# A change to a kernel

A Trainium2 kernel in raw Bass. Each change is traced through the code before it is run; then its result is given, and at the end why.

## The inputs

From the reference program:

~~~python
kernel_name = 'mk_cond_resid_d2_seqx_r4_b7c9f4'
_drawn_inputs = setup_inputs
def setup_inputs(seed: int=0):
    np.random.seed(seed)
    _w = jnp.asarray
    def _rec_inputs():
        import jax
        import jax.numpy as jnp
        _rk = jax.random.key(seed)
        x = -0.000125 + 0.9999 * jax.random.normal(jax.random.fold_in(_rk, 1), (32, 256, 256), jnp.float32)
        _lenS = 256 - jax.random.randint(jax.random.fold_in(_rk, 7), (32,), 0, max(1, 256 // 4) + 1, jnp.int32)
        _lenS2 = 256 - jax.random.randint(jax.random.fold_in(_rk, 8), (32,), 0, max(1, 256 // 4) + 1, jnp.int32)
        cond_1024 = 0.00782532 + 1.00527 * jax.random.normal(jax.random.fold_in(_rk, 11), (32, 256), jnp.float32)
        return (x, cond_1024)
    x, cond_1024 = _rec_inputs()
    def _L0_cond_setup():
        import jax, jax.numpy as jnp
        import numpy as np
        INV_SQRT2 = 0.7071067811865476
        key = jax.random.key(seed)
        k1, k2, k3, k4 = jax.random.split(key, 4)
        B, N, d = (8, 1024, 256)
        scale = 1.0 / np.sqrt(d)
        return {'v': jax.random.normal(k1, (B, N, d), dtype=jnp.float32), 'q_pool': jax.random.normal(k2, (B, d), dtype=jnp.float32), 'W1': jax.random.normal(k3, (d, d), dtype=jnp.float32) * scale, 'b1': jnp.zeros((d,), dtype=jnp.float32), 'W2': jax.random.normal(k4, (d, d), dtype=jnp.float32) * scale, 'b2': jnp.zeros((d,), dtype=jnp.float32)}
    _L0_cond_all = _L0_cond_setup()
    _L0_cond_in = {k: v for k, v in _L0_cond_all.items() if k in ('W1', 'b1', 'W2', 'b2')}
    del _L0_cond_all
    def _L1_cond_setup():
        import jax, jax.numpy as jnp
        import numpy as np
        N, T, D, H = (64, 128, 256, 256)
        key = jax.random.key(seed)
        k1, k2, k3, k4 = jax.random.split(key, 4)
        x = jax.random.normal(k1, (N, T, D), dtype=jnp.float32)
        h0 = jax.random.normal(k2, (N, H), dtype=jnp.float32)
        Wx = jax.random.normal(k3, (D, H), dtype=jnp.float32) / np.sqrt(D)
        Wh = jax.random.normal(k4, (H, H), dtype=jnp.float32) / np.sqrt(H)
        b = jnp.zeros((H,), dtype=jnp.float32)
        return {'x': x, 'h0': h0, 'Wx': Wx, 'Wh': Wh, 'b': b}
    _L1_cond_all = _L1_cond_setup()
    _L1_cond_in = {k: v for k, v in _L1_cond_all.items() if k in ('Wx', 'Wh', 'b')}
    del _L1_cond_all
    return {'x': x, 'cond_1024': cond_1024, 'L0_cond_W1': _L0_cond_in['W1'], 'L0_cond_b1': _L0_cond_in['b1'], 'L0_cond_W2': _L0_cond_in['W2'], 'L0_cond_b2': _L0_cond_in['b2'], 'L1_cond_Wx': _L1_cond_in['Wx'], 'L1_cond_Wh': _L1_cond_in['Wh'], 'L1_cond_b': _L1_cond_in['b']}
def setup_inputs(seed=0):
    import zlib
    import numpy as np
    out = dict(_drawn_inputs(seed))
    spreads = {'L0_cond_b1': (0.0, 0.8), 'L0_cond_b2': (0.0, 0.8), 'L1_cond_b': (0.0, 0.475)}
    factors = {}
    for name, (base, spread) in spreads.items():
        noise = np.random.default_rng([zlib.crc32(name.encode()), seed]).standard_normal(out[name].shape)
        drawn = base * np.exp(spread * noise) if base else spread * noise
        out[name] = jnp.asarray(drawn.astype(out[name].dtype))
    for name, factor in factors.items():
        out[name] = (out[name] * factor).astype(out[name].dtype)
    return out
~~~

## The kernel

This version passes the check below.

~~~python
from contextlib import ExitStack
import concourse.bass as bass
from concourse import mybir
F32 = mybir.dt.float32
BF16 = mybir.dt.bfloat16
ALU = mybir.AluOpType
ACT = mybir.ActivationFunctionType
P = 128
DMA = 16
def build(nc, x, w1_cond, w2, wx, wh, out):
    CHUNKS, HALVES, N = x.shape[1:]
    D = HALVES * P
    B = w1_cond.shape[2] - D - 3
    CS = N // B
    T = CHUNKS * CS
    assert (B, D, T, CS) == (32, 256, 256, 16)
    TURN, PART = 8, 4
    TURNS = T // TURN
    with ExitStack() as ctx:
        def sb(name, shape, dt=F32):
            return ctx.enter_context(nc.sbuf_tensor(name, shape, dt))
        def sem(name):
            return ctx.enter_context(nc.semaphore(name))
        w1_t = sb("w1_t", [P, HALVES, D + B + 3])
        cond_t = w1_t[:, :, D:D + B]
        w2_t = sb("w2_t", [P, HALVES, D])
        wx_sb = sb("wx_sb", [P, HALVES, D])
        wh_sb = sb("wh_sb", [P, HALVES, D])
        half_b = sb("half_b", [P, HALVES, 2])
        ones = sb("ones", [P, P], BF16)
        table_t = sb("table_t", [P, 1])
        z = sb("z", [P, HALVES, B])
        tanh_z = sb("tanh_z", [P, HALVES, B])
        tanh_z2 = sb("tanh_z2", [P, HALVES, B])
        silu2 = sb("silu2", [P, HALVES, B])
        g_t = sb("g_t", [P, HALVES, B])
        x1 = sb("x1", [P, CHUNKS, HALVES, N])
        x_ring = sb("x_ring", [P, HALVES, TURN * B])
        h_ring = sb("h_ring", [P, HALVES, TURN * B])
        bank = [[[ctx.enter_context(nc.psum_tensor(f"bank_{q}{e}{m}", [P, 512], F32)) for m in range(HALVES)]
                 for e in range(2)] for q in range(2)]
        z_ps = [[bank[1][layer][m][:, 256:256 + B] for m in range(HALVES)] for layer in range(2)]
        def z_of(s, m):
            cols = s % PART // 2 * B
            return bank[s // PART][s % 2][m][:, cols:cols + B]
        w1_loaded = [sem(f"w1_loaded_{k}") for k in range(HALVES)]
        w2_loaded = sem("w2_loaded")
        wx_loaded = sem("wx_loaded")
        wh_loaded = sem("wh_loaded")
        x_first_loaded = sem("x_first_loaded")
        x_loaded = [sem(f"x_loaded_{c}") for c in range(CHUNKS)]
        ones_ready = sem("ones_ready")
        half_b_ready = sem("half_b_ready")
        z1_product = sem("z1_product")
        z2_product = sem("z2_product")
        z_ready = sem("z_ready")
        tanh_z1_ready = sem("tanh_z1_ready")
        tanh_z2_ready = sem("tanh_z2_ready")
        silu_ready = sem("silu_ready")
        g_ready = sem("g_ready")
        first_input_ready = sem("first_input_ready")
        input_ready = [sem(f"input_ready_{q}") for q in range(2)]
        z_whole = [sem(f"z_whole_{m}") for m in range(HALVES)]
        h_ready = [[sem(f"h_ready_{s}{m}") for m in range(HALVES)] for s in range(TURN)]
        x1_ready = sem("x1_ready")
        out_ready = sem("out_ready")
        out_stored = sem("out_stored")
        STORES = [(c, 0, CS, (c + 1) * CS // 2) for c in range(CHUNKS - 1)]
        STORES += [(CHUNKS - 1, 0, 8, T // 2 - 4), (CHUNKS - 1, 8, 4, T // 2 - 2), (CHUNKS - 1, 12, 2, T // 2 - 1),
                   (CHUNKS - 1, 14, 1, T // 2), (CHUNKS - 1, 15, 1, T // 2 + 1)]
        FIRST = TURN * B
        block = ctx.enter_context(nc.Block())
        @block.sync
        def _(sp):
            sp.dma_start(w1_t[:, 0, :], w1_cond[:, 0, :]).then_inc(w1_loaded[0], DMA)
            sp.dma_start(w2_t[:], w2).then_inc(w2_loaded, DMA)
            sp.dma_start(x1[:, 0, :, 0:FIRST], x[:, 0, :, 0:FIRST]).then_inc(x_first_loaded, DMA)
            sp.dma_start(wx_sb[:], wx).then_inc(wx_loaded, DMA)
            sp.dma_start(wh_sb[:], wh).then_inc(wh_loaded, DMA)
            sp.dma_start(x1[:, 0, :, FIRST:N], x[:, 0, :, FIRST:N]).then_inc(x_loaded[0], DMA)
            sp.wait_ge(h_ready[5][1], 1)
            for c in range(1, CHUNKS):
                sp.dma_start(x1[:, c, :, :], x[:, c, :, :]).then_inc(x_loaded[c], DMA)
            for c, first, steps, count in STORES:
                sp.wait_ge(out_ready, count)
                cols = slice(first * B, (first + steps) * B)
                sp.dma_start(out[:, c, :, cols], x1[:, c, :, cols]).then_inc(out_stored, DMA)
            sp.wait_ge(out_stored, DMA * len(STORES))
        @block.scalar
        def _(act):
            act.dma_start(w1_t[:, 1, :], w1_cond[:, 1, :]).then_inc(w1_loaded[1], DMA)
            act.wait_ge(ones_ready, 1)
            nc.scalar.activation(table_t[:], ones[:, 0:1], ACT.Tanh)
            act.wait_ge(half_b_ready, 1)
            for m in range(HALVES):
                act.wait_ge(z1_product, m + 1)
                nc.scalar.activation(tanh_z[:, m, :], z_ps[0][m], ACT.Tanh, bias=half_b[:, m, 0:1],
                                     scale=0.5).then_inc(tanh_z1_ready, 1)
                nc.scalar.activation(z[:, m, :], z_ps[0][m], ACT.Identity, bias=w1_t[:, m, D + B:D + B + 1])\
                    .then_inc(z_ready, 1)
            for m in range(HALVES):
                act.wait_ge(z2_product, m + 1)
                nc.scalar.activation(tanh_z2[:, m, :], z_ps[1][m], ACT.Tanh, bias=half_b[:, m, 1:2],
                                     scale=0.25).then_inc(tanh_z2_ready, 1)
            for t in range(T):
                s = t % TURN
                for m in range(HALVES):
                    act.wait_ge(z_whole[m], t + 1)
                    nc.scalar.activation(h_ring[:, m, s * B:(s + 1) * B], z_of(s, m), ACT.Tanh,
                                         bias=w1_t[:, m, D + B + 2:D + B + 3]).then_inc(h_ready[s][m], 1)
        @block.tensor
        def _(pe):
            def by_columns(out, weights, moving, start=False, stop=False):
                for q in range(0, P, 32):
                    done = nc.tensor.matmul(out[q:q + 32], weights[:, q:q + 32], moving,
                                            start=start, stop=stop, skip_group_check=True)
                return done
            def warm_up(n, into):
                for _ in range(n):
                    by_columns(into[:, 256:256 + P], ones[:], ones[:], start=True, stop=True)
            def gate_product(layer, k, m, w_t, operand):
                return by_columns(z_ps[layer][m], w_t[:, k, m * P:(m + 1) * P], operand[:, k, :],
                                  start=(k == 0), stop=(k == HALVES - 1))
            def lay_input(part, e, k, m, opens):
                moving = x_ring[:, k, part * PART * B:(part + 1) * PART * B]\
                    .rearrange("p (s e b) -> p s e b", e=2, b=B)[:, :, e, :]
                into = bank[part][e][m][:, 0:2 * B].rearrange("p (s b) -> p s b", b=B)
                return by_columns(into, wx_sb[:, k, m * P:(m + 1) * P], moving, start=opens)
            def recur(s, k, m, h, start=False):
                return by_columns(z_of(s, m), wh_sb[:, k, m * P:(m + 1) * P], h, start=start, stop=(k == HALVES - 1))
            pe.wait_ge(ones_ready, 1)
            warm_up(22, bank[0][1][0])
            for m in range(HALVES):
                for k in range(HALVES):
                    if m == 0:
                        pe.wait_ge(w1_loaded[k], DMA)
                    done = gate_product(0, k, m, w1_t, cond_t)
                done.then_inc(z1_product, 1)
            warm_up(6, bank[0][1][0])
            pe.wait_ge(w2_loaded, DMA)
            for k in range(HALVES):
                pe.wait_ge(silu_ready, k + 1)
                for m in range(HALVES):
                    done = gate_product(1, k, m, w2_t, silu2)
                    if k == HALVES - 1:
                        done.then_inc(z2_product, 1)
                warm_up(3, bank[0][1][0])
            pe.wait_ge(wh_loaded, DMA)
            for m in range(HALVES):
                for k in range(HALVES):
                    recur(0, k, m, cond_t[:, k, :], start=(k == 0))
            pe.wait_ge(wx_loaded, DMA)
            for m in range(HALVES):
                for k in range(HALVES):
                    if m == 0:
                        pe.wait_ge(first_input_ready, k + 1)
                    done = lay_input(0, 0, k, m, opens=False)
                done.then_inc(z_whole[m], 1)
            pe.wait_ge(first_input_ready, 3)
            for k in range(HALVES):
                for m in range(HALVES):
                    lay_input(0, 1, k, m, opens=(k == 0))
            with nc.Fori(1, TURNS + 1, engines=bass.OrderedEngineSet([pe.engine]), head_slot={pe.engine: 0}) as turn:
                for s in range(TURN):
                    part = 1 - s // PART
                    if s % PART == 0:
                        pe.wait_ge(input_ready[part], turn)
                    for m in range(HALVES):
                        lay_input(part, s % PART // 2, s % 2, m, opens=(s % 2 == 0))
                    for k in range(HALVES):
                        pe.wait_ge(h_ready[s][k], turn)
                        for m in range(HALVES):
                            done = recur((s + 1) % TURN, k, m, h_ring[:, k, s * B:(s + 1) * B])
                            if k == HALVES - 1:
                                done.then_inc(z_whole[m], 1)
        @block.vector
        def _(dve):
            def steps_of(turn, part):
                first = (turn * TURN + part * PART) % CS * B
                return turn * TURN // CS, slice(first, first + PART * B)
            def scale(turn, part, in_place):
                c, cols = steps_of(turn, part)
                raw = x1[:, c, :, cols].rearrange("p k (s b) -> p k s b", b=B)
                ring = x_ring[:, :, part * PART * B:(part + 1) * PART * B].rearrange("p k (s b) -> p k s b", b=B)
                return nc.vector.tensor_tensor(raw if in_place else ring, raw,
                                               g_t[:].unsqueeze(2).to_broadcast([P, HALVES, PART, B]), ALU.mult)
            def scale_first(e, k):
                raw, ring = (a[:, k, 0:PART * B].rearrange("p k (s e b) -> p k s e b", e=2, b=B)[:, :, :, e, :]
                             for a in (x1[:, 0], x_ring))
                halves = raw.shape[1]
                nc.vector.tensor_tensor(ring, raw, g_t[:, k, :].unsqueeze(2).to_broadcast([P, halves, 2, B]), ALU.mult)\
                    .then_inc(first_input_ready, 1)
            def add_out(t, steps=2):
                c, cols = t // CS, slice(t % CS * B, (t % CS + steps) * B)
                s = t % TURN
                nc.vector.tensor_tensor(x1[:, c, :, cols], x1[:, c, :, cols], h_ring[:, :, s * B:(s + steps) * B],
                                        ALU.add).then_inc(out_ready, 1)
            nc.vector.memset(ones[:], 1.0).then_inc(ones_ready, 1)
            for k in range(HALVES):
                dve.wait_ge(w1_loaded[k], DMA)
            nc.vector.tensor_scalar(half_b[:], w1_t[:, :, D + B:D + B + 2], 0.5, None, ALU.mult)\
                .then_inc(half_b_ready, 1)
            for m in range(HALVES):
                dve.wait_ge(z_ready, m + 1)
                dve.wait_ge(tanh_z1_ready, m + 1)
                nc.vector.scalar_tensor_tensor(out=silu2[:, m, :], in0=tanh_z[:, m, :], scalar=1.0, in1=z[:, m, :],
                                               op0=ALU.add, op1=ALU.mult).then_inc(silu_ready, 1)
            dve.wait_ge(x_first_loaded, DMA)
            for m in range(HALVES):
                dve.wait_ge(tanh_z2_ready, m + 1)
                nc.vector.tensor_scalar(g_t[:, m, :], tanh_z2[:, m, :], 0.5, 2.5, ALU.mult, ALU.add)\
                    .then_inc(g_ready, 1)
                dve.wait_ge(g_ready, m + 1)
                scale_first(0, slice(m, m + 1))
            scale_first(1, slice(0, HALVES))
            scale(0, 1, in_place=False).then_inc(input_ready[1], 1)
            dve.wait_ge(first_input_ready, 3)
            scale(0, 0, in_place=True).then_inc(x1_ready, 1)
            dve.wait_ge(input_ready[1], 1)
            scale(0, 1, in_place=True).then_inc(x1_ready, 1)
            for turn in range(TURNS):
                for pair in range(TURN // 2):
                    t = turn * TURN + 2 * pair
                    if turn == 0 and pair % 2 == 0:
                        dve.wait_ge(x1_ready, pair // 2 + 1)
                    if t == T - 2:
                        dve.wait_ge(h_ready[TURN - 2][1], TURNS)
                        add_out(t, steps=1)
                        dve.wait_ge(h_ready[TURN - 1][0], TURNS)
                        dve.wait_ge(h_ready[TURN - 1][1], TURNS)
                        add_out(t + 1, steps=1)
                        break
                    dve.wait_ge(h_ready[2 * pair + 1][1], turn + 1)
                    add_out(t)
                    part = pair // 2
                    if turn + 1 < TURNS:
                        if pair == 0:
                            dve.wait_ge(x_loaded[(turn + 1) * TURN // CS], DMA)
                        if pair % 2 == 0:
                            scale(turn + 1, part, in_place=False).then_inc(input_ready[part], 1)
                        else:
                            dve.wait_ge(input_ready[part], turn + 1 + part)
                            scale(turn + 1, part, in_place=True)
                    elif pair == 0:
                        nc.vector.memset(x_ring[:, :, 0:PART * B], 0.0).then_inc(input_ready[0], 1)
def kernel(**inputs):
    import numpy as np
    import concourse.bacc as bacc
    from concourse.bass_utils import run_bass_kernel_spmd
    def halves_apart(a):
        return np.asarray(a).reshape(2, P, -1).transpose(1, 0, 2)
    steps, features = inputs["x"].shape[1:]
    x = np.transpose(inputs["x"], (2, 1, 0)).reshape(2, P, steps // 16, -1)
    biases = np.stack([inputs["L0_cond_b1"], inputs["L0_cond_b2"], inputs["L1_cond_b"]], axis=1)
    w1_cond = np.concatenate([np.transpose(inputs["L0_cond_W1"]), np.transpose(inputs["cond_1024"]), biases], axis=1)
    laid = {
        "x": x.transpose(1, 2, 0, 3),
        "w1_cond": halves_apart(w1_cond),
        "w2": halves_apart(np.transpose(inputs["L0_cond_W2"])),
        "wx": halves_apart(inputs["L1_cond_Wx"]),
        "wh": halves_apart(inputs["L1_cond_Wh"]),
    }
    nc = bacc.Bacc("TRN2", target_bir_lowering=False, num_devices=1)
    arrays, args = {}, []
    for name, a in laid.items():
        a = np.ascontiguousarray(a)
        arrays[f"in_{name}"] = a
        args.append(nc.dram_tensor(f"in_{name}", a.shape, mybir.dt.from_np(a.dtype), kind="ExternalInput").ap())
    args.append(nc.dram_tensor("out_dram", laid["x"].shape, F32, kind="ExternalOutput").ap())
    build(nc, *args)
    r = run_bass_kernel_spmd(nc, [arrays], core_ids=[0])
    made = r.results[0]["out_dram"].transpose(2, 0, 1, 3).reshape(features, steps, -1)
    return np.ascontiguousarray(np.transpose(made, (2, 1, 0)))
~~~

## The check

Each version is built for the chip and then run in the instruction-level simulator with its race detector on. The run must end, and the outputs must be finite and agree with the reference within bounds. A version can fail by a data race, a semaphore race, a deadlock, NaN or inf, wrong values, a read of memory that it has not written, or a refusal by the build. The simulator fills memory that was never written with NaN and refuses most reads of bytes that still belong to an earlier tile.

## Change 1, to the kernel above

~~~diff
--- before.py
+++ after.py
@@ -7,10 +7,10 @@
 ACT = mybir.ActivationFunctionType
 P = 128
 DMA = 16
-def build(nc, x, w1_cond, w2, wx, wh, out):
+def build(nc, x, w1_cond, w2, wx, wh, b_rows, out):
     CHUNKS, HALVES, N = x.shape[1:]
     D = HALVES * P
-    B = w1_cond.shape[2] - D - 3
+    B = w1_cond.shape[2] - D - 2
     CS = N // B
     T = CHUNKS * CS
     assert (B, D, T, CS) == (32, 256, 256, 16)
@@ -21,13 +21,14 @@
             return ctx.enter_context(nc.sbuf_tensor(name, shape, dt))
         def sem(name):
             return ctx.enter_context(nc.semaphore(name))
-        w1_t = sb("w1_t", [P, HALVES, D + B + 3])
+        w1_t = sb("w1_t", [P, HALVES, D + B + 2])
         cond_t = w1_t[:, :, D:D + B]
         w2_t = sb("w2_t", [P, HALVES, D])
         wx_sb = sb("wx_sb", [P, HALVES, D])
         wh_sb = sb("wh_sb", [P, HALVES, D])
         half_b = sb("half_b", [P, HALVES, 2])
         ones = sb("ones", [P, P], BF16)
+        b_parts = sb("b_parts", [P, D])
         table_t = sb("table_t", [P, 1])
         z = sb("z", [P, HALVES, B])
         tanh_z = sb("tanh_z", [P, HALVES, B])
@@ -37,12 +38,19 @@
         x1 = sb("x1", [P, CHUNKS, HALVES, N])
         x_ring = sb("x_ring", [P, HALVES, TURN * B])
         h_ring = sb("h_ring", [P, HALVES, TURN * B])
-        bank = [[[ctx.enter_context(nc.psum_tensor(f"bank_{q}{e}{m}", [P, 512], F32)) for m in range(HALVES)]
-                 for e in range(2)] for q in range(2)]
-        z_ps = [[bank[1][layer][m][:, 256:256 + B] for m in range(HALVES)] for layer in range(2)]
-        def z_of(s, m):
-            cols = s % PART // 2 * B
-            return bank[s // PART][s % 2][m][:, cols:cols + B]
+        bank_e = [ctx.enter_context(nc.psum_tensor(f"bank_e{q}", [P, 512], F32)) for q in range(2)]
+        bank_l = [[ctx.enter_context(nc.psum_tensor(f"bank_l{q}{e}", [P, 512], F32)) for e in range(2)]
+                  for q in range(2)]
+        gate_bank = [ctx.enter_context(nc.psum_tensor(f"gate_bank_{m}", [P, 512], F32)) for m in range(HALVES)]
+        z_ps = [[gate_bank[m][:, 0:B] for m in range(HALVES)], [bank_l[1][m][:, 256:256 + B] for m in range(HALVES)]]
+        idle_ps = bank_e[1][:, 256:512]
+        def high_half(tile):
+            return tile.bitcast(BF16).rearrange("p (n two) -> p n two", two=2)[:, :, 1]
+        def z_of(s, m, steps=1):
+            part, of = divmod(s, PART)
+            return bank_l[part][of % 2][:, of // 2 * B:(of // 2 + steps) * B] if m else \
+                bank_e[part][:, of * B:(of + steps) * B]
+        b_loaded = sem("b_loaded")
         w1_loaded = [sem(f"w1_loaded_{k}") for k in range(HALVES)]
         w2_loaded = sem("w2_loaded")
         wx_loaded = sem("wx_loaded")
@@ -50,6 +58,8 @@
         x_first_loaded = sem("x_first_loaded")
         x_loaded = [sem(f"x_loaded_{c}") for c in range(CHUNKS)]
         ones_ready = sem("ones_ready")
+        b_cleared = sem("b_cleared")
+        b_ready = sem("b_ready")
         half_b_ready = sem("half_b_ready")
         z1_product = sem("z1_product")
         z2_product = sem("z2_product")
@@ -68,7 +78,7 @@
         STORES = [(c, 0, CS, (c + 1) * CS // 2) for c in range(CHUNKS - 1)]
         STORES += [(CHUNKS - 1, 0, 8, T // 2 - 4), (CHUNKS - 1, 8, 4, T // 2 - 2), (CHUNKS - 1, 12, 2, T // 2 - 1),
                    (CHUNKS - 1, 14, 1, T // 2), (CHUNKS - 1, 15, 1, T // 2 + 1)]
-        FIRST = TURN * B
+        FIRST = PART * B
         block = ctx.enter_context(nc.Block())
         @block.sync
         def _(sp):
@@ -78,17 +88,25 @@
             sp.dma_start(wx_sb[:], wx).then_inc(wx_loaded, DMA)
             sp.dma_start(wh_sb[:], wh).then_inc(wh_loaded, DMA)
             sp.dma_start(x1[:, 0, :, FIRST:N], x[:, 0, :, FIRST:N]).then_inc(x_loaded[0], DMA)
-            sp.wait_ge(h_ready[5][1], 1)
             for c in range(1, CHUNKS):
+                if c == 1:
+                    sp.wait_ge(h_ready[6][1], 1)
+                if c == 2:
+                    sp.wait_ge(h_ready[0][1], 2)
                 sp.dma_start(x1[:, c, :, :], x[:, c, :, :]).then_inc(x_loaded[c], DMA)
             for c, first, steps, count in STORES:
                 sp.wait_ge(out_ready, count)
                 cols = slice(first * B, (first + steps) * B)
                 sp.dma_start(out[:, c, :, cols], x1[:, c, :, cols]).then_inc(out_stored, DMA)
             sp.wait_ge(out_stored, DMA * len(STORES))
+        @block.gpsimd
+        def _(pool):
+            nc.gpsimd.memset(b_parts[:], 0.0).then_inc(b_cleared, 1)
         @block.scalar
         def _(act):
             act.dma_start(w1_t[:, 1, :], w1_cond[:, 1, :]).then_inc(w1_loaded[1], DMA)
+            act.wait_ge(b_cleared, 1)
+            act.dma_start(b_parts[32:97:32, :], b_rows).then_inc(b_loaded, DMA)
             act.wait_ge(ones_ready, 1)
             nc.scalar.activation(table_t[:], ones[:, 0:1], ACT.Tanh)
             act.wait_ge(half_b_ready, 1)
@@ -106,37 +124,43 @@
                 s = t % TURN
                 for m in range(HALVES):
                     act.wait_ge(z_whole[m], t + 1)
-                    nc.scalar.activation(h_ring[:, m, s * B:(s + 1) * B], z_of(s, m), ACT.Tanh,
-                                         bias=w1_t[:, m, D + B + 2:D + B + 3]).then_inc(h_ready[s][m], 1)
+                    nc.scalar.activation(h_ring[:, m, s * B:(s + 1) * B], z_of(s, m), ACT.Tanh)\
+                        .then_inc(h_ready[s][m], 1)
         @block.tensor
         def _(pe):
+            def warm_up(n):
+                for _ in range(n):
+                    nc.tensor.matmul(idle_ps, ones[:], ones[:, 0:1].to_broadcast([P, 256]), start=True, stop=True)
             def by_columns(out, weights, moving, start=False, stop=False):
                 for q in range(0, P, 32):
                     done = nc.tensor.matmul(out[q:q + 32], weights[:, q:q + 32], moving,
                                             start=start, stop=stop, skip_group_check=True)
                 return done
-            def warm_up(n, into):
+            def keep_warm(n):
                 for _ in range(n):
-                    by_columns(into[:, 256:256 + P], ones[:], ones[:], start=True, stop=True)
+                    by_columns(idle_ps, ones[:], ones[:, 0:1].to_broadcast([P, 256]), start=True, stop=True)
             def gate_product(layer, k, m, w_t, operand):
                 return by_columns(z_ps[layer][m], w_t[:, k, m * P:(m + 1) * P], operand[:, k, :],
                                   start=(k == 0), stop=(k == HALVES - 1))
-            def lay_input(part, e, k, m, opens):
-                moving = x_ring[:, k, part * PART * B:(part + 1) * PART * B]\
-                    .rearrange("p (s e b) -> p s e b", e=2, b=B)[:, :, e, :]
-                into = bank[part][e][m][:, 0:2 * B].rearrange("p (s b) -> p s b", b=B)
-                return by_columns(into, wx_sb[:, k, m * P:(m + 1) * P], moving, start=opens)
+            def lay_bias(s, steps, m, opens=True):
+                by_columns(z_of(s, m, steps), high_half(b_parts[:, m * P:(m + 1) * P]), ones[:, 0:steps * B],
+                           start=opens)
+            def lay_input(s, steps, k, m):
+                stride = 2 if m else 1
+                moving = x_ring[:, k, :].rearrange("p (s b) -> p s b", b=B)[:, s:s + (steps - 1) * stride + 1:stride, :]
+                return by_columns(z_of(s, m, steps).rearrange("p (s b) -> p s b", b=B), wx_sb[:, k, m * P:(m + 1) * P],
+                                  moving)
             def recur(s, k, m, h, start=False):
                 return by_columns(z_of(s, m), wh_sb[:, k, m * P:(m + 1) * P], h, start=start, stop=(k == HALVES - 1))
             pe.wait_ge(ones_ready, 1)
-            warm_up(22, bank[0][1][0])
+            warm_up(10)
             for m in range(HALVES):
                 for k in range(HALVES):
                     if m == 0:
                         pe.wait_ge(w1_loaded[k], DMA)
                     done = gate_product(0, k, m, w1_t, cond_t)
                 done.then_inc(z1_product, 1)
-            warm_up(6, bank[0][1][0])
+            keep_warm(2)
             pe.wait_ge(w2_loaded, DMA)
             for k in range(HALVES):
                 pe.wait_ge(silu_ready, k + 1)
@@ -144,29 +168,58 @@
                     done = gate_product(1, k, m, w2_t, silu2)
                     if k == HALVES - 1:
                         done.then_inc(z2_product, 1)
-                warm_up(3, bank[0][1][0])
+            keep_warm(3)
             pe.wait_ge(wh_loaded, DMA)
             for m in range(HALVES):
                 for k in range(HALVES):
                     recur(0, k, m, cond_t[:, k, :], start=(k == 0))
+            pe.wait_ge(b_ready, 2)
+            lay_bias(0, 4, 0, opens=False)
+            lay_bias(0, 2, 1, opens=False)
+            lay_bias(1, 2, 1)
             pe.wait_ge(wx_loaded, DMA)
             for m in range(HALVES):
                 for k in range(HALVES):
                     if m == 0:
                         pe.wait_ge(first_input_ready, k + 1)
-                    done = lay_input(0, 0, k, m, opens=False)
+                    if m == 1 and k == 0:
+                        pe.wait_ge(first_input_ready, 3)
+                    done = lay_input(0, 1 + m, k, m)
                 done.then_inc(z_whole[m], 1)
-            pe.wait_ge(first_input_ready, 3)
             for k in range(HALVES):
-                for m in range(HALVES):
-                    lay_input(0, 1, k, m, opens=(k == 0))
+                lay_input(1, 3, k, 0)
+                lay_input(1, 2, k, 1)
+            def fill(s, turn):
+                if s == 1:
+                    pe.wait_ge(input_ready[1], turn)
+                    lay_bias(4, 4, 0)
+                    lay_input(4, 4, 0, 0)
+                if s == 2:
+                    lay_input(4, 4, 1, 0)
+                    lay_bias(4, 2, 1)
+                if s == 3:
+                    lay_input(4, 2, 0, 1)
+                    lay_input(4, 2, 1, 1)
+                    lay_bias(5, 2, 1)
+                if s == 4:
+                    lay_input(5, 2, 0, 1)
+                    lay_input(5, 2, 1, 1)
+                    lay_bias(0, 4, 0)
+                if s == 5:
+                    pe.wait_ge(input_ready[0], turn)
+                    lay_input(0, 4, 0, 0)
+                    lay_bias(0, 2, 1)
+                    lay_input(0, 2, 0, 1)
+                if s == 6:
+                    lay_input(0, 4, 1, 0)
+                    lay_input(0, 2, 1, 1)
+                if s == 7:
+                    lay_bias(1, 2, 1)
+                    lay_input(1, 2, 0, 1)
+                    lay_input(1, 2, 1, 1)
             with nc.Fori(1, TURNS + 1, engines=bass.OrderedEngineSet([pe.engine]), head_slot={pe.engine: 0}) as turn:
                 for s in range(TURN):
-                    part = 1 - s // PART
-                    if s % PART == 0:
-                        pe.wait_ge(input_ready[part], turn)
-                    for m in range(HALVES):
-                        lay_input(part, s % PART // 2, s % 2, m, opens=(s % 2 == 0))
+                    fill(s, turn)
                     for k in range(HALVES):
                         pe.wait_ge(h_ready[s][k], turn)
                         for m in range(HALVES):
@@ -184,11 +237,10 @@
                 ring = x_ring[:, :, part * PART * B:(part + 1) * PART * B].rearrange("p k (s b) -> p k s b", b=B)
                 return nc.vector.tensor_tensor(raw if in_place else ring, raw,
                                                g_t[:].unsqueeze(2).to_broadcast([P, HALVES, PART, B]), ALU.mult)
-            def scale_first(e, k):
-                raw, ring = (a[:, k, 0:PART * B].rearrange("p k (s e b) -> p k s e b", e=2, b=B)[:, :, :, e, :]
-                             for a in (x1[:, 0], x_ring))
-                halves = raw.shape[1]
-                nc.vector.tensor_tensor(ring, raw, g_t[:, k, :].unsqueeze(2).to_broadcast([P, halves, 2, B]), ALU.mult)\
+            def scale_first(first, steps, k):
+                cols = slice(first * B, (first + steps) * B)
+                raw, ring = (a[:, k, cols].rearrange("p k (s b) -> p k s b", b=B) for a in (x1[:, 0], x_ring))
+                nc.vector.tensor_tensor(ring, raw, g_t[:, k, :].unsqueeze(2).to_broadcast(list(raw.shape)), ALU.mult)\
                     .then_inc(first_input_ready, 1)
             def add_out(t, steps=2):
                 c, cols = t // CS, slice(t % CS * B, (t % CS + steps) * B)
@@ -198,21 +250,28 @@
             nc.vector.memset(ones[:], 1.0).then_inc(ones_ready, 1)
             for k in range(HALVES):
                 dve.wait_ge(w1_loaded[k], DMA)
-            nc.vector.tensor_scalar(half_b[:], w1_t[:, :, D + B:D + B + 2], 0.5, None, ALU.mult)\
+            nc.vector.tensor_scalar(half_b[:], w1_t[:, :, D + B:], 0.5, None, ALU.mult)\
                 .then_inc(half_b_ready, 1)
             for m in range(HALVES):
                 dve.wait_ge(z_ready, m + 1)
                 dve.wait_ge(tanh_z1_ready, m + 1)
                 nc.vector.scalar_tensor_tensor(out=silu2[:, m, :], in0=tanh_z[:, m, :], scalar=1.0, in1=z[:, m, :],
                                                op0=ALU.add, op1=ALU.mult).then_inc(silu_ready, 1)
+            dve.wait_ge(b_loaded, DMA)
+            nc.vector.tensor_tensor(b_parts[64:97, :], b_parts[64:97, :], high_half(b_parts[64:97, :]), ALU.subtract)\
+                .then_inc(b_ready, 1)
+            dve.wait_ge(b_ready, 1)
+            nc.vector.tensor_tensor(b_parts[96:97, :], b_parts[96:97, :], high_half(b_parts[96:97, :]), ALU.subtract)\
+                .then_inc(b_ready, 1)
             dve.wait_ge(x_first_loaded, DMA)
             for m in range(HALVES):
                 dve.wait_ge(tanh_z2_ready, m + 1)
                 nc.vector.tensor_scalar(g_t[:, m, :], tanh_z2[:, m, :], 0.5, 2.5, ALU.mult, ALU.add)\
                     .then_inc(g_ready, 1)
                 dve.wait_ge(g_ready, m + 1)
-                scale_first(0, slice(m, m + 1))
-            scale_first(1, slice(0, HALVES))
+                scale_first(0, 1, slice(m, m + 1))
+            scale_first(1, PART - 1, slice(0, HALVES))
+            dve.wait_ge(x_loaded[0], DMA)
             scale(0, 1, in_place=False).then_inc(input_ready[1], 1)
             dve.wait_ge(first_input_ready, 3)
             scale(0, 0, in_place=True).then_inc(x1_ready, 1)
@@ -251,14 +310,16 @@
         return np.asarray(a).reshape(2, P, -1).transpose(1, 0, 2)
     steps, features = inputs["x"].shape[1:]
     x = np.transpose(inputs["x"], (2, 1, 0)).reshape(2, P, steps // 16, -1)
-    biases = np.stack([inputs["L0_cond_b1"], inputs["L0_cond_b2"], inputs["L1_cond_b"]], axis=1)
-    w1_cond = np.concatenate([np.transpose(inputs["L0_cond_W1"]), np.transpose(inputs["cond_1024"]), biases], axis=1)
+    gate_b = np.stack([inputs["L0_cond_b1"], inputs["L0_cond_b2"]], axis=1)
+    w1_cond = np.concatenate([np.transpose(inputs["L0_cond_W1"]), np.transpose(inputs["cond_1024"]), gate_b], axis=1)
+    b = np.asarray(inputs["L1_cond_b"])
     laid = {
         "x": x.transpose(1, 2, 0, 3),
         "w1_cond": halves_apart(w1_cond),
         "w2": halves_apart(np.transpose(inputs["L0_cond_W2"])),
         "wx": halves_apart(inputs["L1_cond_Wx"]),
         "wh": halves_apart(inputs["L1_cond_Wh"]),
+        "b_rows": np.stack([b, b, b]),
     }
     nc = bacc.Bacc("TRN2", target_bir_lowering=False, num_devices=1)
     arrays, args = {}, []
~~~

### Trace

1. Hunks in order.
- `b_rows` joins the arguments; `w1_t` is `D + B + 2` = 290 columns; new `b_parts` [128, 256] fp32.
- PSUM: `bank_e[0..1]`, `bank_l[0..1][0..1]`, `gate_bank[0..1]`, eight banks; `z_ps[1][m]` in `bank_l[1][m]` columns 256:288; `idle_ps` in `bank_e[1]`; new `z_of`, `high_half`.
- Semaphores `b_loaded`, `b_cleared`, `b_ready`.
- `FIRST` = 128; chunk 1 waits `h_ready[6][1]` 1, chunk 2 waits `h_ready[0][1]` 2.
- GpSimd memset of `b_parts`; ACT DMA into `b_parts[32:97:32, :]`; the tanh loses its bias.
- PE: `warm_up`, `keep_warm`, `lay_bias`, new `lay_input`, new prologue, `fill`.
- DVE: new `scale_first`, two subtracts, a wait on `x_loaded[0]`.
- Host: `b_rows` = three copies of b.

2. `b_parts` writers. The memset increments `b_cleared`; ACT waits for it before the DMA; DVE waits `b_loaded` 16, subtracts, waits `b_ready` 1, subtracts; PE waits `b_ready` 2. Every partition is written before it is read. Is the partition-stepped DMA destination legal? The step lies in dim 0, partitions 32, 64, 96. The Trainium skill's "DMA: Bandwidth & Descriptors" warns of partition steps in non-leading dims; for a stepped dim 0 the Trainium skill does not say. This stays an open build risk.

3. Bias value. Partition 32 holds b, with high half hi. The first subtract covers partitions 64..96: rows 64 and 96 become r = b − hi, and the zero rows stay zero. The second makes row 96 r − hi(r). The matmul against `ones` sums hi(b) + hi(r) + hi(r − hi(r)), which is b to fp32 accuracy. Both inputs start at the same partition; the bf16 view starts 2 bytes in, element-aligned; each element is read at its own word before its write. Both `lay_bias` operands are bf16, weights [128, 32] with step 2; `ones[:, 0:128]` fits [128, 128].

4. `z_of`. For m=0: steps 0..3 in `bank_e[0]` columns 0:128, steps 4..7 in `bank_e[1]`. For m=1: steps 0, 2 in `bank_l[0][0]`, 1, 3 in `bank_l[0][1]`, 4, 6 in `bank_l[1][0]`, 5, 7 in `bank_l[1][1]`. `lay_input(4, 2, k, 1)` takes ring slice 4:7:2, steps 4 and 6, matching the columns. `lay_input(1, 3, k, 0)` takes 1:4, columns 32:128.

5. Prologue accumulation. The Trainium skill's "PSUM — Partial Sum Buffer" states that a starting matmul clears the written-bits of its bank on the quadrants that it writes and that later ones overwrite where bits are clear. `recur(0, 0, m, start=True)` clears `bank_e[0]` and `bank_l[0][0]`. `lay_bias(0, 4, 0, opens=False)` adds on columns 0:32 and overwrites 32:128. `lay_bias(1, 2, 1)` opens `bank_l[0][1]`. Inputs: m=0 gets step 0, then steps 1..3; m=1 gets 0, 2, then 1, 3. `first_input_ready` 1 and 2 cover step 0, and 3 covers steps 1..3. All terms land once.

6. Does PE write `bank_e[0]` while ACT reads step 0 from it? `z_whole[0]` reaches 1 after `lay_input(0, 1, 1, 0)`. ACT then runs `act.wait_ge(z_whole[m], t + 1)` and reads `bank_e[0][:, 0:32]` on all 128 partitions. PE continues with `pe.wait_ge(first_input_ready, 3)`, the m=1 inputs, then `lay_input(1, 3, k, 0)` into `bank_e[0][:, 32:128]`. The wait on `first_input_ready` concerns DVE's scaling, which depends on ACT only up to `tanh_z2_ready`. PE's first wait on `h_ready[0][0]` comes inside the loop, after these writes. So the ACT read and eight PE writes to the same bank and quadrants have no ordering. The PSUM page states that two engines on one bank and quadrant collide even on disjoint columns. The former layout put steps 1, 3 in `bank[0][1][m]`, a different bank from step 0. This is a new unordered same-bank pair.

7. The loop, m=0. `recur(s+1, k, 0)` follows `h_ready[s][k]`; the k=0 wait is ACT's finished read of step s, m=0, from the same bank, so `recur` is ordered. ACT's read of step s+1 starts after `z_whole[0]`; PE then does `recur(s+1, 1, 1)` and `fill(s+1)` with no wait. The banks ACT may hold during `fill(s)` are those of step s.
- s=1: ACT holds `bank_e[0]`, `bank_l[0][1]`; fill writes `bank_e[1]`. Last read step 7 of the previous turn, waited at its s=7.
- s=2: holds `bank_e[0]`, `bank_l[0][0]`; writes `bank_e[1]`, `bank_l[1][0]`.
- s=3: holds `bank_e[0]`, `bank_l[0][1]`; writes `bank_l[1][0]`, `bank_l[1][1]`.
- s=4: holds `bank_e[1]`, `bank_l[1][0]`; writes `bank_l[1][1]`, `bank_e[0]` (step 3 read done by `h_ready[3][0]`).
- s=5: holds `bank_e[1]`, `bank_l[1][1]`; writes `bank_e[0]`, `bank_l[0][0]`.
- s=6: the same targets, against `bank_e[1]`, `bank_l[1][0]`.
- s=7: writes `bank_l[0][1]`, last read at step 3.
No pair meets. For m=1, `recur(s+1, 0, 1)` runs while ACT may read step s, m=1, in the other-parity bank.

8. Timeliness of laying. Step 4, m=0 is complete at s=2, m=1 at fill(3), before `recur(4)`; step 5, m=1 at fill(4); step 0 at fill(6); step 1, m=1 at fill(7). Each opening bias precedes its inputs and any `recur`. `idle_ps` starts clear `bank_e[1]` only before its opening at turn 1, s=1. `z_ps[1]` reads end before `lay_bias(4, 2, 1)`, through `tanh_z2_ready`, `first_input_ready`.

9. `x_ring` reuse. DVE overwrites part 0 after `h_ready[1][1]` ≥ turn+1; the last PE read is fill(7) of the prior trip, or the prologue, which precedes `recur(1)`, whose `z_whole` leads to that tanh. Part 1 is overwritten after `h_ready[5][1]`; its last read is fill(4), before `recur(5)`. `input_ready[1]` is 1 from the prologue and turn+2 after DVE turn `turn`; PE trip n needs n at s=1, supplied at step 5 of the trip before. `input_ready[0]`: trip 1 needs 1 at s=5, given at pair 0; trip 32 needs 32, given by the memset. No cycle.

10. Loads. `scale(0, 1)` reads columns 128:256, now under `x_loaded[0]`, and the new wait precedes it. Chunk 1 issues after step 6; DVE needs it at its turn 1, pair 0 (`2 * 8 // 16` = 1), and step 6 needs nothing from it. Chunk 2 issues after step 8 and is needed at DVE turn 3. Each slot keeps its own semaphore. The removed `warm_up(3, …)` carried no waits.

11. Weighing. Values, counts and loop bank use hold. The structural fault is step 6: `lay_input(1, 3, k, 0)` writes `bank_e[0]` with nothing ordering it against ACT's tanh read of step 0 in that bank, on every schedule. The columns are disjoint, so a report depends on the detector judging by bank; the check counts bank conflicts as races. A build refusal of `b_parts[32:97:32, :]` or of the strided weights would come earlier but rests on no printed rule. The forecast is a PSUM bank race in the prologue, with a pass as the main alternative.

Verdict before the run: it fails with a data race (chance of passing: 36 in 100).

### Result

The version failed with a data race.

~~~text
PsumBankConflict: PSUM bank conflict (core 0): Activation READ(bank_e0) and the earlier PE WRITE(bank_e0) both use PSUM bank 0, partitions 0-31, and nothing orders them: the earlier instruction is PE instruction #107 and engine Activation is only synchronized with PE instructions through #98.
Prior Instruction I-1281 :  PE Matmult out=[dt.float32@bank_e0_set+32:[[512, 32], [1, 96]]] in=[dt.float32@x_ring_set+32:[[512, 128], [1, 96]], dt.float32@wx_sb_set:[[512, 128], [1, 32]]] start_tensor_calc=False stop_tensor_calc=False tile_size=(128, 32) tile_position=(0, 0) 
Current Instruction I-138 : ACT Activation wait:S[z_whole_0]>=1 out=[dt.float32@h_ring_set:[[512, 128], [1, 32]]] in=[dt.float32@bank_e0_set:[[512, 128], [1, 32]], 0, 1, 0] func=ActivationFunctionType.Tanh  update:S[h_ready_00]++1
~~~

## Trying a fix

Step 6 found this fault. PE #107 is the first matmul of `lay_input(1, 3, k, 0)`, into `bank_e0` columns 32:128; the ACT read is the step 0 tanh, ordered only through #98, which raised `z_whole_0`. The repair must supply the missing wait for that read, `h_ready[0][0]`.

~~~diff
--- before.py
+++ after.py
@@ -187,4 +187,5 @@
                     done = lay_input(0, 1 + m, k, m)
                 done.then_inc(z_whole[m], 1)
+            pe.wait_ge(h_ready[0][0], 1)
             for k in range(HALVES):
                 lay_input(1, 3, k, 0)
~~~

`h_ready[0][0]` rises only when ACT has finished reading step 0 from `bank_e[0]`, so every later prologue write there is ordered. That tanh needs only `z_whole[0]` at 1, already raised, so no cycle forms, and the loop's wait for 1 on trip 1 still holds. `lay_input(1, 2, k, 1)` meets only a read of `bank_l[0][0]`, another bank. The remaining risk is a hidden fault in the in-place bias split or the reordered loop, which steps 3 and 7 to 9 leave small. Chance of passing: 88 in 100.

The patched version failed with a data race.

~~~text
RaceCondition: Single-core race (core 0)
READ(x1) without proper synchronization with prior op WRITE(x1) which is DVE instruction #262, but this READ is only synchronized with DVE instructions through #260.
Prior Instruction I-2022 : DVE TensorTensor wait:S[input_ready_1]>=32 out=[dt.float32@x1_set+15744:[[16384, 128], [512, 2], [1, 128]]] in=[dt.float32@x1_set+15744:[[16384, 128], [512, 2], [1, 128]], dt.float32@g_t_set:[[64, 128], [32, 2], [0, 4], [1, 32]]] op=AluOpType.mult 
Current Instruction I-2029 : DVE TensorTensor wait:S[h_ready_51]>=32 out=[dt.float32@x1_set+15744:[[16384, 128], [512, 2], [1, 64]]] in=[dt.float32@x1_set+15744:[[16384, 128], [512, 2], [1, 64]], dt.float32@h_ring_set+128:[[512, 128], [256, 2], [1, 64]]] op=AluOpType.add  update:S[out_ready]++1
  F
~~~

### A second try, on top of the first

The PSUM conflict is gone; a race it hid now shows. The message, cut after "F", puts the unsynchronized write at DVE #262, turn 30's in-place scale of part 1, which increments nothing. The read is turn 31's `add_out` at pair 2, after `h_ready_51` 32, covering only #260, the ring scale that raised `input_ready[1]` to 32. Formerly PE waited `input_ready[0]` at s=4, before `recur(5)`, so that tanh also followed the memset, #264. Change 1's `fill` waits at s=5, after `recur(5)`. Earlier turns are covered by pair 1's own wait on `input_ready[0]`, which turn 31 skips. The repair must give turn 31 that wait. Moving the PE wait back to s=4 would also serve, but would undo the new filling order.

~~~diff
--- before.py
+++ after.py
@@ -304,4 +304,5 @@
                     elif pair == 0:
                         nc.vector.memset(x_ring[:, :, 0:PART * B], 0.0).then_inc(input_ready[0], 1)
+                        dve.wait_ge(input_ready[0], TURNS)
 def kernel(**inputs):
     import numpy as np
~~~

Turns 0 to 30 raise `input_ready[0]` to 31 and the memset makes it 32, equal to `TURNS`, so the wait ends without help from PE and covers #262. Pair 3's adds read the same scaled part and follow it. Earlier turns keep their waits, and turn 0 has `x1_ready`. The run had already reached the last turn, so little remains unseen: the last adds, the final stores and the values of the split bias. Chance of passing: 93 in 100.

The patched version passed the check.

The run confirms both waits together; no run tested the second alone, and the patched version was not run on a chip. Both add real order and remove the reported faults. The first also orders `lay_input(1, 2, k, 1)`, whose bank is free, after the first tanh; laying steps 1 to 3 before the increment would also serve. "would undo the new filling order" is untrue: the PE wait can move to s=4 alone, with every fill left in place.

## Why change 1 failed

The rule comes from the Trainium skill's "PSUM — Partial Sum Buffer": two engines on one bank and quadrant collide even on disjoint columns. The original kernel sent the late prologue writes to `bank[0][1][m]`, another bank than step 0's.

A chip would be harmed if the accesses overlap in time: by that page, status 1004 and mostly wrong read data (not run).

The second fault has another rule: the check orders a DVE read after an earlier DVE write only through a semaphore wait or an explicit drain, and queue order is not enough. An instruction without an increment is covered when the increment of a later DVE compute instruction is waited for, directly or through PE and ACT. The original kernel had such a path in the last turn by way of PE's wait for `x_ring` part 0; nothing in the DVE block asked for it. On a trn2 chip, a stale read between two consecutive DVE instructions was measured to disappear with one DVE instruction in between, and here #263 to #265 lie between the write and the read. The second wait therefore supplies order that the check demands, and no run shows that a chip would have read stale data without it.

The trace in hindsight. Step 6 decided the first fault: it named the pair in the message, and its eight writes recount as 2 × 4. Two remarks in step 7 are not exact. `fill(1)` and `fill(5)` do wait, on `input_ready`, which does not order ACT's read of the current step. At s=3 and s=7 `recur(s+1, k, 0)` writes the other `bank_e`, not the bank of step s; PE has already waited for every earlier read of that bank.

The runs settle the doubts of steps 2 and 11: the build accepted `b_parts[32:97:32, :]` and the strided `high_half` weights, and the detector judges by bank and quadrant, not by column. The patched version leaves the loop's `fill` and the bias lines as they were, which agrees with steps 3, 7 and 8 in the simulator; the stepped DMA on a chip is not run.

The trace named no second fault. Step 9 placed the `input_ready[0]` wait at s=5 and checked counts, cycles and the reuse of `x_ring`, but not what else the old place at s=4 had ordered: the reads of `x1` in the last turn.

To carry over. When a change packs several steps into one PSUM bank, list every matmul into that bank issued after the semaphore increment that releases the reader, in the prologue as well as the loop. Each that writes partitions in a quadrant being read must be ordered after that read, by a direct wait or through other waits, or move ahead of the increment, since disjoint columns give no protection. When a change moves a wait later, also list every access that the wait ordered for other engines, the last turn included, where the code may skip a wait that covers the other turns.
